# A change to a kernel

A Trainium2 kernel in raw Bass. Each change is traced through the code before it is run; then its result is given, and at the end why.

## The inputs

The reference program's inputs, by name, type and shape:

~~~text
x: float32 [8, 256, 128]
ctx_768: float32 [8, 512, 96]
mask_BxS2_bf1: bool [8, 512]
g_xattn: float32 [4]
g_ffn: float32 [4]
L0_xattn_Wq: float32 [128, 128]
L0_xattn_bq: float32 [128]
L0_xattn_Wk: float32 [96, 128]
L0_xattn_bk: float32 [128]
L0_xattn_Wv: float32 [96, 128]
L0_xattn_bv: float32 [128]
L0_xattn_Wo: float32 [128, 128]
L0_xattn_bo: float32 [128]
L0_ffn_W_exp: float32 [128, 512]
L0_ffn_b_exp: float32 [512]
L0_ffn_up_weights: float32 [9, 256, 2, 2]
L0_ffn_up_bias: float32 [512]
L0_ffn_down_weights: float32 [9, 256, 2, 2]
L0_ffn_W_con: float32 [512, 128]
L0_ffn_b_con: float32 [128]
L0_ffn_down_bias: float32 [128]
L1_xattn_Wq: float32 [128, 1024]
L1_xattn_Wk: float32 [96, 1024]
L1_xattn_Wv: float32 [96, 1024]
L1_xattn_Wo: float32 [1024, 128]
L1_xattn_bo: float32 [128]
L1_xattn_q_down: float32 [128, 32]
L1_xattn_q_up: float32 [32, 1024]
L1_xattn_q_alpha: float32 [1]
L1_xattn_k_down: float32 [96, 32]
L1_xattn_k_up: float32 [32, 1024]
L1_xattn_k_alpha: float32 [1]
L1_xattn_v_down: float32 [96, 32]
L1_xattn_v_up: float32 [32, 1024]
L1_xattn_v_alpha: float32 [1]
L1_xattn_o_down: float32 [1024, 32]
L1_xattn_o_up: float32 [32, 128]
L1_xattn_o_alpha: float32 [1]
L1_xattn_Wk_ipa: float32 [96, 1024]
L1_xattn_Wv_ipa: float32 [96, 1024]
L1_ffn_w_router: float32 [128, 8]
L1_ffn_w_up: float32 [7, 128, 512]
L1_ffn_w_gate: float32 [7, 128, 512]
L1_ffn_w_down: float32 [7, 512, 128]
L1_ffn_ws_up: float32 [128, 512]
L1_ffn_ws_gate: float32 [128, 512]
L1_ffn_ws_down: float32 [512, 128]
L2_xattn_Wq: float32 [128, 1024]
L2_xattn_Wk: float32 [96, 1024]
L2_xattn_Wv: float32 [96, 1024]
L2_xattn_Wo: float32 [1024, 128]
L2_xattn_bo: float32 [128]
L2_ffn_col_emb: float32 [16, 128]
L2_ffn_gate_w1: float32 [128, 64]
L2_ffn_gate_b1: float32 [64]
L2_ffn_gate_w2: float32 [64, 16]
L2_ffn_gate_b2: float32 [16]
L2_ffn_W_cols: float32 [16, 128, 32]
L2_ffn_b_cols: float32 [16, 32]
L2_ffn_proj_w: float32 [512, 128]
L2_ffn_proj_b: float32 [128]
L2_ffn_ln_g: float32 [128]
L2_ffn_ln_b: float32 [128]
L3_xattn_Wq: float32 [128, 128]
L3_xattn_Wk: float32 [96, 128]
L3_xattn_Wv: float32 [96, 128]
L3_xattn_Wo: float32 [128, 128]
L3_ffn_Wr: float32 [128, 8]
L3_ffn_br: float32 [8]
L3_ffn_W_up: float32 [4, 128, 341]
L3_ffn_b_up: float32 [4, 341]
L3_ffn_W_down: float32 [8, 341, 128]
L3_ffn_b_down: float32 [8, 128]
~~~

## The kernel

This version passes the check below. Parts that the changes do not touch are left out, as marked.

~~~python
from contextlib import ExitStack
import numpy as np
import concourse.bass as bass
from concourse import mybir
ALU = mybir.AluOpType
ACT = mybir.ActivationFunctionType
AXX = mybir.AxisListType.X
F32 = mybir.dt.float32
F16 = mybir.dt.float16
BF16 = mybir.dt.bfloat16
U8 = mybir.dt.uint8
U32 = mybir.dt.uint32
I32 = mybir.dt.int32
P = 128
B, SQ, D = 8, 256, 128
SK, DC = 512, 96
QT = SQ // P
KC = SK // P
NT = B * QT
HEADS = 16
HG = 4
NG = HEADS // HG
EPS = 1e-5
CLAMP = 10000.0
IPA = 4
RANK = 32
HIDE_ROW, HIDE_KEY = 30000.0, -30000.0
W_SCALE = 64.0
SHIFT_K = 64.0
MASK_Q, MASK_K = 60000.0, 60000.0
SEMAPHORES = []
def alloc(nc, ctx, name):
    def sb(n, shape, dt=F32):
        return ctx.enter_context(nc.sbuf_tensor(f"{name}_{n}", shape, dt))
    def ps(n, shape, dt=F32):
        return ctx.enter_context(nc.psum_tensor(f"{name}_{n}", shape, dt))
    def sem(n):
        SEMAPHORES.append(nc.alloc_semaphore(f"{name}_{n}"))
        return SEMAPHORES[-1]
# ... lines 40 to 50 left out
    def __init__(self, name, clip, bias, mask, out_bias, gate, opening_fill, step_fill):
        self.opening_fill, self.step_fill = opening_fill, step_fill
        self.name, self.clip, self.bias, self.mask, self.out_bias, self.gate = name, clip, bias, mask, out_bias, gate
        self.dh = D // HEADS
        self.scale = self.dh ** -0.5
        self.shift_k = MASK_K if mask else 1.0
        self.turns = {}
        for key in self.bank_order():
            self.turns[key] = len(self.turns)
# ... lines 60 to 80 left out
def narrow_attention(nc, sh, dram, res, const, folding=None):
    x_res, gates = res
    ident, identh, ones, eps, dense = const
# ... lines 84 to 86 left out
        sb, ps, sem = alloc(nc, ctx, sh.name)
# ... lines 88 to 95 left out
        xn, xnT = sb("xn", [P, QT, D]), sb("xnT", [P, SQ])
# ... lines 97 to 110 left out
        bank = ps("bank", [P, 512])
        loaded, preset, stats_ready, rstd_ready = sem("loaded"), sem("preset"), sem("stats_ready"), sem("rstd_ready")
        zeroed = sem("zeroed")
# ... lines 114 to 130 left out
        block = ctx.enter_context(nc.Block())
        loads = [(wk[0:DC, :], dram["Wk"]), (wv[0:DC, :], dram["Wv"])]
# ... lines 133 to 473 left out
PAIRS = HEADS // 2
# ... lines 475 to 479 left out
    def __init__(self, name, ipa, gate):
        self.name, self.ipa, self.gate = name, ipa, gate
        self.scale = 64 ** -0.5
        self.keys = SK - IPA if ipa else SK
        self.turns, self.hi_turns = {}, {}
        for n in self.steps():
            for key in self.mid_uses(n) + self.end_uses(n):
                self.turns[key] = len(self.turns)
                if key[0] in ("K", "Q", "XT"):
                    self.hi_turns[key] = len(self.hi_turns)
# ... lines 490 to 503 left out
        b, at = divmod(n, PAIRS)
# ... lines 505 to 510 left out
        if at in (3, 4) and 0 <= b - 1 < B:
# ... lines 512 to 515 left out
def wide_attention(nc, sh, dram, res, const):
    x_res, gates = res
    ident, identh, ones, eps = const
    ipa = sh.ipa
    inner = HEADS * 64
    with ExitStack() as ctx:
        sb, ps, sem = alloc(nc, ctx, sh.name)
# ... lines 523 to 525 left out
        wq_pair, wk_pair, wv_pair = ([sb(f"{n}_{part}", [P, inner], F16) for part in ("hi", "lo")]
                                     for n in ("wq", "wk", "wv"))
# ... lines 528 to 530 left out
        ctx_hi, ctx_lo = ([sb(f"ctx_{part}{i}", [P, SK], F16) for i in range(2)] for part in ("hi", "lo"))
        stats, mv = sb("stats", [P, NT, 6]), sb("mv", [P, NT, 2])
        lnv, rstd = sb("lnv", [P, NT]), sb("rstd", [P, NT])
        xn = sb("xn", [P, QT, D])
        xnT_hi, xnT_lo = sb("xnT_hi", [P, SQ], F16), sb("xnT_lo", [P, SQ], F16)
        k_hi, k_lo = ([sb(f"k_{part}{i}", [P, SK], F16) for i in range(8)] for part in ("hi", "lo"))
        q_hi, q_lo = ([sb(f"q_{part}{i}", [P, 2, SQ], F16) for i in range(4)] for part in ("hi", "lo"))
# ... lines 538 to 573 left out
        hi_ready = sem("hi_ready")
# ... lines 575 to 594 left out
        block = ctx.enter_context(nc.Block())
        loads = [(wk[0:DC, :], dram["Wk"]), (wq[:, :], dram["Wq"]), (wv[0:DC, :], dram["Wv"]),
                 (tail[:, :], dram["tail"]), (sel_sum[:, :, :], dram["sel_sum"]), (sel_r[:, :, :], dram["sel_r"]),
                 (wo[:, :, :], dram["Wo"].rearrange("(i p) n -> p i n", p=P)), (bo[:, :], dram["bo"].unsqueeze(0))]
# ... lines 599 to 919 left out
        def _(dve):
# ... lines 921 to 1004 left out
            if ipa:
# ... lines 1006 to 1024 left out
                for hh in range(2):
                    src = setup_ps(4 + hh)[:, 0:PAIRS * B * IPA].rearrange("p (i b t) -> p b i t", i=PAIRS, b=B)
                    dst = sel_w[:, :, :].rearrange("p b (i h t) -> p b i h t", i=PAIRS, h=2)
# ... lines 1028 to 1030 left out
                for hh in range(2):
                    for i in range(2):
                        dst = g_all[:, 8 * i:8 * i + 8, :].rearrange("p (a h) n -> p a h n", h=2)
# ... lines 1034 to 1039 left out
            for n in sh.steps():
# ... lines 1041 to 1046 left out
                    take(key)
                if at == 6 and 1 <= b + 2 < B:
                    normalise(b + 2)
                if ipa and at == 6 and 0 <= b < B:
# ... lines 1051 to 1057 stand in the diff
        stats, mv = sb("stats", [P, NT, 6]), sb("mv", [P, NT, 2])
        lnv, rstd = sb("lnv", [P, NT]), sb("rstd", [P, NT])
        turned = [ps(f"turned{i}", [P, 4, P]) for i in range(2)]
        loaded = sem("loaded")
# ... lines 1062 to 1064 left out
        turned_ready = sem("turned_ready")
        xnT_ready = sem("xnT_ready")
        with nc.Block() as block:
            @block.sync
# ... lines 1069 to 1074 stand in the diff
            def _(dve):
                for t in range(NT):
                    ins = dve.bn_stats(stats[:, t, :], x_res[:, t, :])
                ins.then_inc(stats_ready, 1)
                dve.wait_ge(stats_ready, 1)
                for t in range(NT):
                    ins = dve.bn_aggr(mv[:, t, :], stats[:, t, :])
                ins.then_inc(stats_ready, 1)
                dve.wait_ge(rstd_ready, 2)
                for t in range(NT):
                    ins = dve.tensor_scalar(xn[:, t, :], x_res[:, t, :], mv[:, t, 0:1], rstd[:, t:t + 1],
                                            ALU.subtract, ALU.mult)
                    if t % 4 == 3:
                        ins.then_inc(xn_ready, 1)
            @block.scalar
            def _(act):
                act.wait_ge(stats_ready, 2)
                act.activation(lnv[:, :], mv[:, :, 1], ACT.Ln, bias=eps[:, 0:1]).then_inc(rstd_ready, 1)
                act.wait_ge(rstd_ready, 1)
                act.activation(rstd[:, :], lnv[:, :], ACT.Exp, scale=-0.5).then_inc(rstd_ready, 1)
                for k in range(NT // 4):
                    act.wait_ge(turned_ready, k + 1)
                    act.copy(xnT[:, k * 512:(k + 1) * 512], turned[k % 2][:, :, :].rearrange("p t n -> p (t n)"))\
                       .then_inc(xnT_ready, 1)
            @block.tensor
            def _(pe):
                for k in range(NT // 4):
                    pe.wait_ge(xn_ready, k + 1)
                    if k >= 2:
                        pe.wait_ge(xnT_ready, k - 1)
                    for t in range(4):
                        ins = pe.transpose(turned[k % 2][:, t, :], xn[:, 4 * k + t, :], ident[:, :])
                    ins.then_inc(turned_ready, 1)
TB = 512
TT = TB // P
def mlp(nc, name, x_res, xnT, ones, func, jobs, scale=1.0):
    split = isinstance(xnT, tuple)
# ... lines 1112 to 1115 left out
    with ExitStack() as ctx:
        sb, ps, sem = alloc(nc, ctx, name + "m")
        chunks = max(len(j["up"]) for j in jobs)
        hid = [[sb(f"hid{i}_{c}", [P, TB]) for c in range(chunks)] for i in range(2)]
        sg = [sb(f"sg{i}", [P, TB]) for i in range(2)] if gated else None
        up_ps = [ps(f"up{i}", [P, TB]) for i in range(2)]
        gate_ps = [ps(f"gate{i}", [P, TB]) for i in range(2)] if gated else None
        down_ps = [ps(f"down{i}", [P, TT, D]) for i in range(2)]
        up_ready = sem("up_ready")
        sg_ready = sem("sg_ready")
# ... lines 1126 to 1232 left out
    hidden, stages = 512, 9
    matrix_ops, row_ops = 2 * 9 * 6, 9 * 6
    def __init__(self, nc, ctx, name, w):
        sb, _, sem = alloc(nc, ctx, name)
        hidden, stages = self.hidden, self.stages
        self.w = w
        self.w_exp, self.w_conT, self.b_exp = sb("w_exp", [P, hidden]), sb("w_conT", [P, hidden]), sb("b_exp", [1, hidden])
        self.up_bias, self.rows = sb("up_bias", [1, hidden]), sb("rows", [1, 2, D])
        self.up, self.down = sb("up", [P, stages, 1024]), sb("down", [P, stages, 1024])
        self.t = sb("t", [P, 4, hidden // 2])
        self.t_row = sb("t_row", [1, 4, hidden // 2])
        self.loaded = sem("loaded")
        self.matrix_step, self.row_step = sem("matrix_step"), sem("row_step")
    def load(self, act):
        w = self.w
        loads = [(self.w_exp[:, :], w["W_exp"]), (self.w_conT[:, :], w["W_conT"]), (self.b_exp[:, :], w["b_exp"].unsqueeze(0)),
                 (self.up_bias[:, :], w["up_bias"].unsqueeze(0)), (self.rows[:, 0, :], w["b_con"].unsqueeze(0)),
                 (self.rows[:, 1, :], w["down_bias"].unsqueeze(0))]
        for dst, src in ((self.up, w["up_weights"]), (self.down, w["down_weights"])):
            for n in range(self.stages):
                loads.append((dst[:, n, :], src[n].rearrange("k o i -> (k o i)").partition_broadcast(P)))
        for dst, src in loads:
# ... lines 1255 to 1259 left out
        first, second = divmod(which, 2)
        part = [t[:, i, :].rearrange("p (b s) -> p b s", s=n) for i in range(4)]
# ... lines 1262 to 1271 left out
        ins = eng.tensor_tensor(v[:, :, second, :], part[2 * second], part[2 * second + 1], ALU.add)
# ... lines 1273 to 1289 left out
def butterfly_ffn(nc, name, x_res, gates, const, ready):
    ident, _, _, _, ones, _ = const
    with ExitStack() as ctx:
        sb, ps, sem = alloc(nc, ctx, name)
        xn, xnT = sb("xn", [P, NT, D]), sb("xnT", [P, NT * P])
# ... lines 1295 to 1297 left out
        with ExitStack() as c2:
            _, ps, sem = alloc(nc, c2, name + "b")
            turned, column = ps("turned", [P, 4, D]), ps("column", [P, 4])
            turned_ready = sem("turned_ready")
            with nc.Block() as block:
                @block.vector
                def _(dve):
                    dve.wait_ge(turned_ready, 1)
                    dve.tensor_copy(w_con[:, :, :], turned[:, :, :])
                    dve.tensor_copy(bias[:, :], column[:, :])
                @block.tensor
                def _(pe):
                    for c in range(4):
                        at = slice(c * P, (c + 1) * P)
                        pe.matmul(column[:, c:c + 1], ready.b_exp[0:1, at], ones[0:1, 0:1], start=True, stop=False)
                        pe.matmul(column[:, c:c + 1], ready.up_bias[0:1, at], ones[0:1, 0:1], start=False, stop=True)
                    for c in range(4):
                        ins = pe.transpose(turned[:, c, :], ready.w_conT[:, c * P:(c + 1) * P], ident[:, :])
                    ins.then_inc(turned_ready, 1)
# ... lines 1317 to 1398 stand in the diff
    hidden = cols * neurons
    with ExitStack() as ctx:
        sb, ps, sem = alloc(nc, ctx, name)
        xn, xnT = sb("xn", [P, NT, D]), sb("xnT", [P, NT * P])
# ... lines 1403 to 1407 left out
        iota = sb("iota", [P, cols])
        weight = sb("weight", [P, NT, cols])
# ... lines 1410 to 1417 left out
        with ExitStack() as c2:
            sb2, ps, sem = alloc(nc, c2, name + "r")
# ... lines 1420 to 1425 left out
            gate_ps, sim_ps, ce_ps = ps("gate_ps", [P, NT, cols]), ps("sim_ps", [P, NT, cols]), ps("ce_ps", [P, cols])
            step, reci = sem("step"), sem("reci")
            act_step = sem("act_step")
            hg_ready, hg_done = sem("hg_ready"), sem("hg_done")
            gate_ready, ce_ready, sim_ready = sem("gate_ready"), sem("ce_ready"), sem("sim_ready")
# ... lines 1431 to 1451 left out
                def _(act):
                    act.wait_ge(step, 4)
                    act.activation(norm[:, :], n2[:, :], ACT.Sqrt)
                    act.activation(ce_n[:, :], ce_n[:, :], ACT.Sqrt).then_inc(act_step, 1)
                    for k in range(4):
                        act.wait_ge(hg_ready, k + 1)
                        act.activation(hg[:, k * 512:(k + 1) * 512], hg_ps[k % 2][:, :], ACT.Gelu, bias=b1[:, 0:1])\
                           .then_inc(hg_done, 1)
                    act.wait_ge(gate_ready, 1)
                    act.activation(sig[:, :, :], gate_ps[:, :, :], ACT.Sigmoid).then_inc(act_step, 1)
                    act.wait_ge(step, 11)
                    act.activation(e[:, :, :], z[:, :, :], ACT.Exp).then_inc(act_step, 1)
                @block.vector
                def _(dve):
                    def over(a):
                        return a[:, :].unsqueeze(2).broadcast_to([P, NT, cols])
# ... lines 1468 to 1516 left out
            up_ready = sem("up_ready")
# ... lines 1518 to 1520 left out
            hT_ready = sem("hT_ready")
            y_ready = sem("y_ready")
            y_done = sem("y_done")
            step, rstd_ready = sem("step"), sem("rstd_ready")
# ... lines 1525 to 1558 left out
                    def hidden_values(t):
                        act.wait_ge(up_ready, t + 1)
                        act.activation(hc[t % 2][:, :, :], up_ps[t % 2][:, :].rearrange("p (c n) -> p c n", c=cols), ACT.Gelu)\
                           .then_inc(hc_ready, 1)
# ... lines 1563 to 1610 left out
def choice_ffn(nc, name, x_res, gates, const, io, w):
    ident, _, _, _, ones, _ = const
# ... lines 1613 to 1616 left out
    with ExitStack() as ctx:
        sb, ps, sem = alloc(nc, ctx, name)
        xn, xnT = sb("xn", [P, NT, D]), sb("xnT", [P, NT * P])
        wr, br = sb("wr", [P, experts]), sb("br", [1, experts])
        wu, bu = sb("wu", [P, groups, width]), sb("bu", [P, 3, groups])
        wu_hi, wu_lo = sb("wu_hi", [P, groups, width], F16), sb("wu_lo", [P, groups, width], F16)
        x_hi, x_lo = sb("x_hi", [P, NT * P], F16), sb("x_lo", [P, NT * P], F16)
        wd, bd = sb("wd", [P, experts, 3, D]), sb("bd", [1, experts, D])
        same, before, masks = sb("same", [P, P]), sb("before", [P, P]), sb("masks", [P, rounds * tries], U32)
        weight = sb("weight", [P, experts, NT])
        loads = [(wr[:, :], w["Wr"]), (br[:, :], w["br"].unsqueeze(0)), (wu[:, :, :], w["W_up"].rearrange("g p f -> p g f")),
                 (bd[:, :, :], w["b_down"].unsqueeze(0)), (same[:, :], io["c_same"]), (before[:, :], io["c_before"]),
                 (masks[:, :], io["c_masks"])]
        for c, (at, n) in enumerate(spans):
# ... lines 1631 to 1633 left out
        with ExitStack() as c2:
            sb2, ps, sem = alloc(nc, c2, name + "r")
            logits, turned = ps("logits", [P, NT, experts]), ps("turned", [P, P])
# ... lines 1637 to 1647 left out
            step, e_ready, late = sem("step"), sem("e_ready"), sem("late")
# ... lines 1649 to 1651 left out
            hi_ready = sem("hi_ready")
            with nc.Block() as block:
                @block.gpsimd
                def _(pool):
                    pool.wait_ge(hi_ready, 1)
                    pool.tensor_tensor(x_lo[:, :], xnT[:, :], x_hi[:, :], ALU.subtract)
# ... lines 1658 to 1674 left out
                def _(act):
                    act.copy(x_hi[:, :], xnT[:, :]).then_inc(hi_ready, 1)
                    act.activation(wu_hi[:, :, :], wu[:, :, :], ACT.Copy, scale=W_SCALE).then_inc(hi_ready, 1)
                    act.wait_ge(step, 2)
                    act.activation(e[:, :, :], z[:, :, :], ACT.Exp).then_inc(e_ready, 1)
                @block.vector
                def _(dve):
                    def over(a):
                        return a[:, :].unsqueeze(2).broadcast_to([P, NT, experts])
# ... lines 1684 to 1698 left out
                    with dve.Fori(0, rounds) as i:
# ... lines 1700 to 1712 left out
                        dve.tensor_reduce(least_f, held[:, :], AXX, ALU.max).then_inc(settled, 1)
                    dve.wait_ge(settled, rounds + 1)
                    dve.tensor_scalar(gt[:, :], p[:, :], least_f, None, ALU.is_gt, ALU.add, accum_out=n_gt[:, :]).then_inc(step, 1)
                    dve.tensor_scalar(eq[:, :], p[:, :], least_f, None, ALU.is_equal, ALU.add, accum_out=n_eq[:, :]).then_inc(step, 1)
                    dve.wait_ge(step, 7)
                    dve.tensor_tensor_scan(rank[:, :], ones[:, 0:P], eq[:, :], 0.0, ALU.mult, ALU.add).then_inc(step, 1)
                    dve.wait_ge(pe_step, 3)
                    dve.tensor_scalar(kept[:, :], count_ps[:, 1:2], -1.0, float(chosen), ALU.mult, ALU.add).then_inc(step, 1)
                    dve.wait_ge(step, 9)
                    dve.tensor_tensor(room[:, :], kept[:, :], count_ps[:, 2:3], ALU.subtract).then_inc(step, 1)
# ... lines 1723 to 1726 left out
                    dve.tensor_tensor(rank[:, :], over_it[:, :], gt[:, :], ALU.add).then_inc(late, 1)
# ... lines 1728 to 1732 left out
        jobs = []
        for g in range(groups):
            up = [((wu_hi[:, g, at:at + n], wu_lo[:, g, at:at + n]), None, bu[0:n, c, g:g + 1], n) for c, (at, n) in enumerate(spans)]
            jobs.append({"up": up, "down": [([wd[0:n, e, c, :] for c, (_, n) in enumerate(spans)], [bd[0:1, e, :]],
                                             weight[:, e, :]) for e in (2 * g, 2 * g + 1)]})
        mlp(nc, name, x_res, (x_hi, x_lo), ones, ACT.Silu, jobs, scale=1.0 / W_SCALE)
def program(nc, io, layers):
    SEMAPHORES.clear()
    with ExitStack() as ctx:
        sb, ps, sem = alloc(nc, ctx, "top")
        x_res = sb("x_res", [P, NT, D])
        gates = sb("gates", [P, 8])
        gates_in = sb("gates_in", [P, 8])
        ident, bsel, ones = sb("ident", [P, P]), sb("bsel", [P, P]), sb("ones", [P, SK])
        identb, identh = sb("identb", [P, P], BF16), sb("identh", [P, P], F16)
        cvec, eps = sb("cvec", [P, 2]), sb("eps", [P, 1])
# ... lines 1749 to 1756 stand in the diff
                for dst, src in ((x_res[:, :, :], io["x"].rearrange("b (t p) d -> p (b t) d", p=P)),
                                 (gates_in[:, 0:4], io["g_xattn"].partition_broadcast(P)),
                                 (gates_in[:, 4:8], io["g_ffn"].partition_broadcast(P)),
# ... lines 1760 to 1762 left out
                    sp.dma_start(dst, src).then_inc(loaded, 16)
                for name in ("L0x", "L3x"):
                    for what in "kq":
                        rows = io[f"scratch_{name}_{what}"].rearrange("(h s d) n -> s h d n", h=HEADS, s=4)[3]
                        tail = io[f"c_{name}_{what}_tail"].unsqueeze(0).broadcast_to(list(rows.shape))
                        sp.dma_start(rows, tail).then_inc(stored, 16)
# ... lines 1769 to 1774 stand in the diff
                act.activation(gates[:, :], gates_in[:, :], ACT.Tanh).then_inc(ready, 1)
            @block.vector
# ... lines 1777 to 1782 stand in the diff
                dve.tensor_copy(mask_f[:, :], mask_in[:, :]).then_inc(ready, 1)
                dve.wait_ge(ready, 2)
                dve.tensor_scalar(mask_h[:, :], mask_f[:, :], 1.0, MASK_K, ALU.subtract, ALU.mult).then_inc(ready, 2)
        const = (ident, identb, cvec, bsel, ones, eps)
# ... lines 1787 to 1830 left out
        with nc.Block() as block:
            @block.sync
            def _(sp):
                sp.dma_start(io["out"].rearrange("b (t p) d -> p (b t) d", p=P), x_res[:, :, :]).then_inc(stored, 16)
                sp.wait_ge(stored, 16)
def constants():
    row = np.arange(P)
    ctx_tail = {}
    for n, hidden in (("", 0), ("_ipa", IPA)):
# ... lines 1840 to 1856 left out
    for name, shift_k, mask_q in (("L0x", 1.0, 0.0), ("L3x", MASK_K, MASK_Q)):
        tails[f"c_{name}_k_tail"] = np.zeros((8, SK), np.float16)
        tails[f"c_{name}_k_tail"][1:3] = shift_k
        tails[f"c_{name}_q_tail"] = np.zeros((8, SQ), np.float16)
# ... lines 1861 to 1866 stand in the diff
            "c_same": (row[:, None] % 8 == row % 8).astype(np.float32),
            "c_before": ((row[:, None] % 8 == row % 8) & (row[:, None] < row)).astype(np.float32),
            "c_masks": np.tile((np.arange(1, 8, dtype=np.uint32) << np.arange(27, -1, -3, dtype=np.uint32)[:, None])
# ... lines 1870 to 1872 left out
def kernel(**inputs):
# ... lines 1874 to 1881 left out
    for layer in ("L0", "L3"):
        heads = np.asarray(arrays.pop(f"{layer}_xattn_Wo")).reshape(2, 2, HG, D // HEADS, D)
        rows = np.zeros((HG, 4, D // HEADS, 2, D), np.float32)
        rows[:, 0:2] = heads.transpose(2, 1, 3, 0, 4)
        arrays[f"{layer}_xattn_Wo_rows"] = rows.reshape(P, 2, D)
    arrays["L0_ffn_W_conT"] = np.ascontiguousarray(np.asarray(arrays.pop("L0_ffn_W_con")).T)
    arrays["L3_ffn_b_upT"] = np.ascontiguousarray(np.asarray(arrays.pop("L3_ffn_b_up")).T)
    arrays |= constants()
# ... lines 1890 to 1895 stand in the diff
        io[f"scratch_{name}_q"] = nc.dram_tensor(f"scratch_{name}_q", (32 * HEADS, SQ), F16).ap()
    io["out"] = nc.dram_tensor("out_x", (B, SQ, D), F32, kind="ExternalOutput").ap()
    program(nc, io, LAYERS)
    result = run_bass_kernel_spmd(nc, [{f"in_{n}": a for n, a in arrays.items()}], core_ids=[0])
    return result.results[0]["out_x"]
~~~

## The check

Each version is built for the chip and then run in the instruction-level simulator with its race detector on. The run must end, and the outputs must be finite and agree with the reference within bounds. A version can fail by a data race, a semaphore race, a deadlock, NaN or inf, wrong values, a read of memory that it has not written, or a refusal by the build. The simulator fills memory that was never written with NaN and refuses most reads of bytes that still belong to an earlier tile.

## Change 1, to the kernel above

~~~diff
--- before.py
+++ after.py
@@ -1051,7 +1051,7 @@
                     small_softmax(b)
                 if at == 1 and 1 <= b <= B:
                     invert(b - 1)
-def layernorm_all(nc, name, x_res, xn, xnT, const, loads):
+def layernorm_all(nc, name, x_res, xn, xnT, const, loads, later=()):
     ident, _, _, _, _, eps = const
     with ExitStack() as ctx:
         sb, ps, sem = alloc(nc, ctx, name + "n")
@@ -1069,6 +1069,8 @@
             def _(sp):
                 for dst, src in loads:
                     sp.dma_start(dst, src).then_inc(loaded, 16)
+                for dst, src, arrived in later:
+                    sp.dma_start(dst, src).then_inc(arrived, 16)
                 if loads:
                     sp.wait_ge(loaded, 16 * len(loads))
             @block.vector
@@ -1317,82 +1319,313 @@
         mlp(nc, name, x_res, xnT, ones, ACT.Gelu, [{
             "up": [(ready.w_exp[:, c * P:(c + 1) * P], None, bias[:, c:c + 1], P) for c in range(4)],
             "down": [([w_con[:, c, :] for c in range(4)], [ready.rows[0:1, 0, :], ready.rows[0:1, 1, :]], gates[:, 4:5])]}])
+ROUTED, TILES = 7, 22
+AHEAD = 12
+class Routed:
+    def __init__(self):
+        shared = [("shared", t) for t in range(NT)]
+        self.jobs = shared[:AHEAD] + [("routed", i) for i in range(TILES)] + shared[AHEAD:]
+        self.step_of = {job: s for s, job in enumerate(self.jobs)}
+    def routed_at(self, s):
+        return self.jobs[s][1] if 0 <= s < len(self.jobs) and self.jobs[s][0] == "routed" else None
+    def routed_upto(self, s):
+        return sum(kind == "routed" for kind, _ in self.jobs[:s + 1])
 def expert_ffn(nc, name, x_res, gates, const, io, w):
-    ones = const[4]
-    hidden, routed = 512, 7
+    ident, ones = const[0], const[4]
+    hidden = 512
+    sh = Routed()
+    jobs, steps = sh.jobs, len(sh.jobs)
     with ExitStack() as ctx:
         sb, ps, sem = alloc(nc, ctx, name)
         xn, xnT = sb("xn", [P, NT, D]), sb("xnT", [P, NT * P])
-        wu, wg = sb("wu", [P, routed + 1, hidden]), sb("wg", [P, routed + 1, hidden])
-        wd = sb("wd", [P, routed + 1, 4, D])
-        pairs = {n: [sb(f"{n}_{part}", [P, routed + 1, hidden], F16) for part in ("hi", "lo")] for n in ("wu", "wg")}
+        wu, wg = sb("wu", [P, ROUTED + 1, hidden]), sb("wg", [P, ROUTED + 1, hidden])
+        wd = sb("wd", [P, ROUTED + 1, 4, D])
+        wu_hi, wu_lo, wg_hi, wg_lo = (sb(n, [P, ROUTED + 1, hidden], F16) for n in ("wu_hi", "wu_lo", "wg_hi", "wg_lo"))
         x_hi, x_lo = sb("x_hi", [P, NT * P], F16), sb("x_lo", [P, NT * P], F16)
-        wr, iota = sb("wr", [P, 8]), sb("iota", [P, 8])
-        weight = sb("weight", [P, 8, NT])
-        layernorm_all(nc, name, x_res, xn, xnT, const, [
-            (wr[:, :], w["w_router"]), (iota[:, :], io["c_iota8"]),
-            (wu[:, 0:routed, :], w["w_up"].rearrange("e p n -> p e n")), (wu[:, routed, :], w["ws_up"]),
-            (wg[:, 0:routed, :], w["w_gate"].rearrange("e p n -> p e n")), (wg[:, routed, :], w["ws_gate"]),
-            (wd[:, routed, :, :], w["ws_down"].rearrange("(c p) n -> p c n", p=P))]
-            + [(wd[:, e, :, :], w["w_down"][e].rearrange("(c p) n -> p c n", p=P)) for e in range(routed)])
+        wr, iota, before = sb("wr", [P, 8]), sb("iota", [P, 8]), sb("before", [P, P])
+        seg, marks, tile_no = sb("seg", [P, 8, NT]), sb("marks", [P, NT]), sb("tile_no", [P, TILES])
+        router_loaded, shared_loaded, up_loaded, down_loaded = (
+            sem(n) for n in ("router_loaded", "shared_loaded", "up_loaded", "down_loaded"))
+        layernorm_all(nc, name, x_res, xn, xnT, const, [], [
+            (wr[:, :], w["w_router"], router_loaded), (iota[:, :], io["c_iota8"], router_loaded),
+            (before[:, :], io["c_earlier"], router_loaded), (seg[:, :, :], io["c_seg"], router_loaded),
+            (marks[:, :], io["c_marks"], router_loaded), (tile_no[:, :], io["c_tile_no"], router_loaded),
+            (wg[:, ROUTED, :], w["ws_gate"], shared_loaded), (wu[:, ROUTED, :], w["ws_up"], shared_loaded),
+            (wd[:, ROUTED, :, :], w["ws_down"].rearrange("(c p) n -> p c n", p=P), shared_loaded),
+            (wg[:, 0:ROUTED, :], w["w_gate"].rearrange("e p n -> p e n"), up_loaded),
+            (wu[:, 0:ROUTED, :], w["w_up"].rearrange("e p n -> p e n"), up_loaded)]
+            + [(wd[:, e, :, :], w["w_down"][e].rearrange("(c p) n -> p c n", p=P), down_loaded) for e in range(ROUTED)])
         with ExitStack() as c2:
             sb2, ps, sem = alloc(nc, c2, name + "r")
-            logits = ps("logits", [P, NT, 8])
-            top, p_top, first = sb2("top", [P, NT]), sb2("p_top", [P, NT]), sb2("first", [P, NT])
-            z, e, eq, at = (sb2(n, [P, NT, 8]) for n in ("z", "e", "eq", "at"))
-            logits_ready, e_ready, step = sem("logits_ready"), sem("e_ready"), sem("step")
-            hi_ready = sem("hi_ready")
+            top, p_top, first, slot_f, w_tok = (sb2(n, [P, NT]) for n in ("top", "p_top", "first", "slot_f", "w_tok"))
+            z, e, eq, at, pos = (sb2(n, [P, NT, 8]) for n in ("z", "e", "eq", "at", "pos"))
+            total, upto, excl, over = (sb2(n, [P, 8, NT]) for n in ("total", "upto", "excl", "over"))
+            used, ends, base = sb2("used", [P, 8]), sb2("ends", [P, 8]), sb2("base", [P, 8])
+            passed, of_tile = sb2("passed", [P, TILES, 6]), sb2("of_tile", [P, TILES])
+            expert_i = sb2("expert_i", [P, TILES], I32)
+            put_at, get_at = sb2("put_at", [P, NT], U32), sb2("get_at", [P, NT], U32)
+            xs, ys, yg = sb2("xs", [P, TILES, D]), sb2("ys", [P, TILES, D]), sb2("yg", [P, NT, D])
+            xt_hi, xt_lo = ([sb2(f"xt_{part}{i}", [P, P], F16) for i in range(3)] for part in ("hi", "lo"))
+            sg, h, hT = ([sb2(f"{n}{i}", [P, hidden]) for i in range(2)] for n in ("sg", "h", "hT"))
+            up_ps, gate_ps = ([ps(f"{n}{i}", [P, hidden]) for i in range(2)] for n in ("up", "gate"))
+            hT_ps, route_ps = ps("hT_ps", [P, 4, P]), ps("route_ps", [P, 4, P])
+            y_ps, xT_ps = ps("y_ps", [P, 512])[:, 0:D], ps("xT_ps", [P, 512])[:, 0:P]
+            logits, within, totals = (route_ps[:, i, :].rearrange("p (t e) -> p t e", e=8) for i in range(3))
+            logits_ready, e_ready, one_hot_ready, ranks_ready = (
+                sem(n) for n in ("logits_ready", "e_ready", "one_hot_ready", "ranks_ready"))
+            step, tiles_ready, slots_ready = sem("step"), sem("tiles_ready"), sem("slots_ready")
+            x_hi_ready, x_lo_ready, w_hi_ready, w_ready = (
+                sem(n) for n in ("x_hi_ready", "x_lo_ready", "w_hi_ready", "w_ready"))
+            put, y_stored = sem("put"), sem("y_stored")
+            xs_loaded = [sem(f"xs_loaded{i}") for i in range(2)]
+            got = [sem(f"got{i}") for i in range(4)]
+            xT_ready, xt_hi_ready, xt_ready = sem("xT_ready"), sem("xt_hi_ready"), sem("xt_ready")
+            gate_ready, up_ready, sg_ready, h_ready = (sem(n) for n in ("gate_ready", "up_ready", "sg_ready", "h_ready"))
+            hT_ready, hT_taken, y_ready, y_taken = (sem(n) for n in ("hT_ready", "hT_taken", "y_ready", "y_taken"))
+            half = TILES // 2
+            x_slots, y_slots = io["x_slots"], io["y_slots"]
             with nc.Block() as block:
+                @block.sync
+                def _(sp):
+                    sp.wait_ge(put, 16 * NT)
+                    for i in range(2):
+                        rows = x_slots[i * half * P:(i + 1) * half * P, :]
+                        sp.dma_start(xs[:, i * half:(i + 1) * half, :], rows.rearrange("(t p) d -> p t d", p=P))\
+                          .then_inc(xs_loaded[i], 16)
+                    for i in range(TILES):
+                        sp.wait_ge(y_taken, sh.step_of["routed", i] + 1)
+                        sp.dma_start(y_slots[i * P:(i + 1) * P, :], ys[:, i, :]).then_inc(y_stored, 16)
+                @block.gpsimd
+                def _(pool):
+                    for k in range(4):
+                        cols = slice(k * 512, (k + 1) * 512)
+                        pool.wait_ge(x_hi_ready, k + 1)
+                        pool.tensor_tensor(x_lo[:, cols], xnT[:, cols], x_hi[:, cols], ALU.subtract).then_inc(x_lo_ready, 1)
+                    pool.wait_ge(io["slots_cleared"], 32)
+                    pool.wait_ge(slots_ready, 2)
+                    for t in range(NT):
+                        pool.indirect_dma_start(x_slots, bass.IndirectOffsetOnAxis(ap=put_at[:, t:t + 1], axis=0), xn[:, t, :],
+                                                None).then_inc(put, 16)
+                    pool.wait_ge(y_stored, 16 * TILES)
+                    for t in range(NT):
+                        pool.indirect_dma_start(yg[:, t, :], None, y_slots,
+                                                bass.IndirectOffsetOnAxis(ap=get_at[:, t:t + 1], axis=0)).then_inc(got[t // 4], 16)
                 @block.tensor
                 def _(pe):
+                    def front(s):
+                        kind, i = jobs[s]
+                        if s >= 2:
+                            pe.wait_ge(h_ready, s - 1)
+                        if kind == "shared":
+                            pe.wait_ge(x_lo_ready, i // 4 + 1)
+                            pe.wait_ge(w_ready, 1)
+                            hi, lo = (x[:, i * P:(i + 1) * P] for x in (x_hi, x_lo))
+                            def of(pair):
+                                return pair[:, ROUTED, :]
+                        else:
+                            pe.wait_ge(xt_ready, i + 1)
+                            pe.wait_ge(w_ready, ROUTED + 1)
+                            hi, lo = xt_hi[i % 3][:, :], xt_lo[i % 3][:, :]
+                            def of(pair):
+                                return pair[:, bass.ds(expert[i], 1), :].rearrange("p a n -> p (a n)")
+                        for dst, w_hi, w_lo, done in ((gate_ps, wg_hi, wg_lo, gate_ready), (up_ps, wu_hi, wu_lo, up_ready)):
+                            pe.matmul(dst[s % 2][:, :], hi, of(w_lo), start=True, stop=False)
+                            pe.matmul(dst[s % 2][:, :], hi, of(w_hi), start=False, stop=False)
+                            pe.matmul(dst[s % 2][:, :], lo, of(w_hi), start=False, stop=True).then_inc(done, 1)
+                    def turn_hidden(s):
+                        pe.wait_ge(h_ready, s + 1)
+                        if s:
+                            pe.wait_ge(hT_taken, s)
+                        for c in range(4):
+                            ins = pe.transpose(hT_ps[:, c, :], h[s % 2][:, c * P:(c + 1) * P], ident[:, :])
+                        ins.then_inc(hT_ready, 1)
+                    def down(s):
+                        kind, i = jobs[s]
+                        pe.wait_ge(hT_taken, s + 1)
+                        if s:
+                            pe.wait_ge(y_taken, s)
+                        if kind == "routed":
+                            pe.wait_ge(down_loaded, 16 * ROUTED)
+                        for c in range(4):
+                            if kind == "shared":
+                                wdc = wd[:, ROUTED, c, :]
+                            else:
+                                wdc = wd[:, bass.ds(expert[i], 1), c, :].rearrange("p a n -> p (a n)")
+                            ins = pe.matmul(y_ps, hT[s % 2][:, c * P:(c + 1) * P], wdc, start=(c == 0), stop=(c == 3))
+                        ins.then_inc(y_ready, 1)
+                    def turn_tokens(i):
+                        if i == 0 or i == half:
+                            pe.wait_ge(xs_loaded[i // half], 16)
+                        if i:
+                            pe.wait_ge(xt_ready, i)
+                        pe.transpose(xT_ps, xs[:, i, :], ident[:, :]).then_inc(xT_ready, 1)
+                    expert = {}
+                    pe.wait_ge(router_loaded, 16 * 6)
                     for t in range(NT):
                         ins = pe.matmul(logits[:, t, :], xnT[:, t * P:(t + 1) * P], wr[:, :], start=True, stop=True)
                     ins.then_inc(logits_ready, 1)
+                    pe.wait_ge(shared_loaded, 16 * 3)
+                    for s in range(steps + 2):
+                        if s == 2:
+                            pe.wait_ge(one_hot_ready, 1)
+                            flat = eq[:, :, :].rearrange("p t e -> p (t e)")
+                            pe.matmul(route_ps[:, 2, :], ones[:, 0:P], flat, start=True, stop=True)
+                            pe.matmul(route_ps[:, 1, :], before[:, :], flat, start=True, stop=True).then_inc(ranks_ready, 1)
+                        ahead = sh.routed_at(s + 1)
+                        if ahead is not None:
+                            if ahead == 0:
+                                pe.wait_ge(tiles_ready, 1)
+                            expert[ahead] = pe.value_load(expert_i[0:1, ahead:ahead + 1], min_val=0, max_val=ROUTED - 1)
+                        if s < steps:
+                            front(s)
+                        ahead = sh.routed_at(s + 2)
+                        if ahead is not None:
+                            turn_tokens(ahead)
+                        if 1 <= s <= steps:
+                            turn_hidden(s - 1)
+                        if s >= 2:
+                            down(s - 2)
                 @block.scalar
                 def _(act):
-                    act.copy(x_hi[:, :], xnT[:, :]).then_inc(hi_ready, 1)
-                    for n in range(routed + 1):
-                        act.activation(pairs["wu"][0][:, n, :], wu[:, n, :], ACT.Copy, scale=W_SCALE)
-                        act.activation(pairs["wg"][0][:, n, :], wg[:, n, :], ACT.Copy, scale=W_SCALE).then_inc(hi_ready, 1)
-                        if n == 3:
-                            act.wait_ge(step, 2)
-                            act.activation(e[:, :, :], z[:, :, :], ACT.Exp).then_inc(e_ready, 1)
+                    def split(n):
+                        act.activation(wg_hi[:, n, :], wg[:, n, :], ACT.Copy, scale=W_SCALE)
+                        act.activation(wu_hi[:, n, :], wu[:, n, :], ACT.Copy, scale=W_SCALE).then_inc(w_hi_ready, 1)
+                    act.copy(x_hi[:, 0:512], xnT[:, 0:512]).then_inc(x_hi_ready, 1)
+                    act.wait_ge(shared_loaded, 16 * 3)
+                    split(ROUTED)
+                    for k in range(1, 4):
+                        act.copy(x_hi[:, k * 512:(k + 1) * 512], xnT[:, k * 512:(k + 1) * 512]).then_inc(x_hi_ready, 1)
+                    act.wait_ge(step, 2)
+                    act.activation(e[:, :, :], z[:, :, :], ACT.Exp).then_inc(e_ready, 1)
+                    for s in range(steps + 1):
+                        if s < steps:
+                            act.wait_ge(gate_ready, s + 1)
+                            if s >= 2:
+                                act.wait_ge(h_ready, s - 1)
+                            act.activation(sg[s % 2][:, :], gate_ps[s % 2][:, :], ACT.Silu, scale=1.0 / W_SCALE).then_inc(sg_ready, 1)
+                        ahead = sh.routed_at(s + 2)
+                        if ahead is not None:
+                            act.wait_ge(xT_ready, ahead + 1)
+                            if ahead >= 3:
+                                act.wait_ge(up_ready, sh.step_of["routed", ahead - 3] + 1)
+                            act.copy(xt_hi[ahead % 3][:, :], xT_ps).then_inc(xt_hi_ready, 1)
+                        if s >= 1:
+                            act.wait_ge(hT_ready, s)
+                            if s >= 3:
+                                act.wait_ge(y_ready, s - 2)
+                            act.copy(hT[(s - 1) % 2][:, :], hT_ps[:, :, :].rearrange("p c n -> p (c n)")).then_inc(hT_taken, 1)
+                        if 3 <= s < 3 + ROUTED:
+                            if s == 3:
+                                act.wait_ge(up_loaded, 16 * 2)
+                            split(s - 3)
                 @block.vector
                 def _(dve):
-                    def over(a):
+                    def over_experts(a):
                         return a[:, :].unsqueeze(2).broadcast_to([P, NT, 8])
-                    dve.wait_ge(logits_ready, 1)
-                    dve.tensor_reduce(top[:, :], logits[:, :, :], AXX, ALU.max).then_inc(step, 1)
-                    dve.wait_ge(step, 1)
-                    dve.tensor_tensor(z[:, :, :], logits[:, :, :], over(top), ALU.subtract).then_inc(step, 1)
-                    dve.wait_ge(hi_ready, 1)
-                    dve.tensor_tensor(x_lo[:, :], xnT[:, :], x_hi[:, :], ALU.subtract)
-                    for n in range(routed + 1):
-                        dve.wait_ge(hi_ready, n + 2)
-                        for m, src in (("wu", wu), ("wg", wg)):
-                            dve.scalar_tensor_tensor(pairs[m][1][:, n, :], src[:, n, :], W_SCALE, pairs[m][0][:, n, :],
-                                                     ALU.mult, ALU.subtract)
-                    dve.wait_ge(e_ready, 1)
-                    dve.reduce_sum(p_top[:, :], e[:, :, :], AXX).then_inc(step, 1)
-                    dve.tensor_tensor(eq[:, :, :], logits[:, :, :], over(top), ALU.is_equal).then_inc(step, 1)
-                    dve.wait_ge(step, 4)
-                    dve.scalar_tensor_tensor(at[:, :, :], eq[:, :, :], -100.0,
-                                             iota[:, :].unsqueeze(1).broadcast_to([P, NT, 8]), ALU.mult, ALU.add).then_inc(step, 1)
-                    dve.wait_ge(step, 5)
-                    dve.tensor_reduce(first[:, :], at[:, :, :], AXX, ALU.min).then_inc(step, 1)
-                    dve.reciprocal(top[:, :], p_top[:, :]).then_inc(step, 1)
-                    dve.wait_ge(step, 7)
-                    dve.tensor_tensor(eq[:, :, :], at[:, :, :], over(first), ALU.is_equal).then_inc(step, 1)
-                    dve.tensor_scalar(p_top[:, :], top[:, :], gates[:, 5:6], 2.0, ALU.mult, ALU.mult).then_inc(step, 1)
-                    dve.wait_ge(step, 9)
-                    dve.tensor_tensor(weight[:, :, :].rearrange("p e t -> p t e"), eq[:, :, :], over(p_top), ALU.mult)
-        jobs = []
-        for e in range(routed + 1):
-            up = [tuple(tuple(part[:, e, c * P:(c + 1) * P] for part in pairs[n]) for n in ("wu", "wg")) + (None, P)
-                  for c in range(4)]
-            col = weight[:, e, :] if e < routed else gates[:, 5:6]
-            jobs.append({"up": up, "down": [([wd[:, e, c, :] for c in range(4)], [], col)]})
-        mlp(nc, name, x_res, (x_hi, x_lo), ones, ACT.Silu, jobs, scale=1.0 / W_SCALE)
+                    def split(n, k):
+                        dve.wait_ge(w_hi_ready, k)
+                        for src, hi, lo in ((wg, wg_hi, wg_lo), (wu, wu_hi, wu_lo)):
+                            ins = dve.scalar_tensor_tensor(lo[:, n, :], src[:, n, :], W_SCALE, hi[:, n, :], ALU.mult, ALU.subtract)
+                        ins.then_inc(w_ready, 1)
+                    def hidden_values(s):
+                        dve.wait_ge(sg_ready, s + 1)
+                        dve.wait_ge(up_ready, s + 1)
+                        if s >= 2:
+                            dve.wait_ge(hT_ready, s - 1)
+                        dve.scalar_tensor_tensor(h[s % 2][:, :], up_ps[s % 2][:, :], 1.0 / W_SCALE, sg[s % 2][:, :],
+                                                 ALU.mult, ALU.mult).then_inc(h_ready, 1)
+                    def take(s):
+                        kind, i = jobs[s]
+                        dve.wait_ge(y_ready, s + 1)
+                        if kind == "shared":
+                            dve.scalar_tensor_tensor(x_res[:, i, :], y_ps, gates[:, 5:6], x_res[:, i, :],
+                                                     ALU.mult, ALU.add).then_inc(y_taken, 1)
+                        else:
+                            dve.tensor_copy(ys[:, i, :], y_ps).then_inc(y_taken, 1)
+                    def choose():
+                        dve.wait_ge(logits_ready, 1)
+                        dve.tensor_reduce(top[:, :], logits, AXX, ALU.max).then_inc(step, 1)
+                        dve.wait_ge(step, 1)
+                        dve.tensor_tensor(z[:, :, :], logits, over_experts(top), ALU.subtract).then_inc(step, 1)
+                        dve.tensor_tensor(eq[:, :, :], logits, over_experts(top), ALU.is_equal).then_inc(step, 1)
+                        dve.wait_ge(step, 3)
+                        dve.scalar_tensor_tensor(at[:, :, :], eq[:, :, :], -100.0,
+                                                 iota[:, :].unsqueeze(1).broadcast_to([P, NT, 8]), ALU.mult, ALU.add).then_inc(step, 1)
+                        dve.wait_ge(step, 4)
+                        dve.tensor_reduce(first[:, :], at[:, :, :], AXX, ALU.min).then_inc(step, 1)
+                        dve.wait_ge(step, 5)
+                        dve.tensor_tensor(eq[:, :, :], at[:, :, :], over_experts(first), ALU.is_equal).then_inc(one_hot_ready, 1)
+                    def place():
+                        dve.wait_ge(ranks_ready, 1)
+                        dve.tensor_copy(total[:, :, :], totals.rearrange("p t e -> p e t")).then_inc(step, 1)
+                        dve.wait_ge(step, 6)
+                        flat = [a[:, :, :].rearrange("p e t -> p (e t)") for a in (upto, seg, total)]
+                        dve.tensor_tensor_scan(*flat, 0.0, ALU.mult, ALU.add).then_inc(step, 1)
+                        dve.wait_ge(step, 7)
+                        dve.tensor_tensor(excl[:, :, :], upto[:, :, :], total[:, :, :], ALU.subtract)
+                        dve.tensor_tensor(over[:, :, :], upto[:, :, NT - 1:NT].broadcast_to([P, 8, NT]),
+                                          marks[:, :].unsqueeze(1).broadcast_to([P, 8, NT]), ALU.is_gt).then_inc(step, 1)
+                        dve.wait_ge(step, 8)
+                        dve.reduce_sum(used[:, :], over[:, :, :], AXX).then_inc(step, 1)
+                        dve.wait_ge(step, 9)
+                        dve.tensor_tensor_scan(ends[:, :], ones[:, 0:8], used[:, :], 0.0, ALU.mult, ALU.add).then_inc(step, 1)
+                        dve.wait_ge(step, 10)
+                        dve.tensor_tensor(used[:, :], ends[:, :], used[:, :], ALU.subtract).then_inc(step, 1)
+                        dve.tensor_tensor(passed[:, :, :], tile_no[:, :].unsqueeze(2).broadcast_to([P, TILES, 6]),
+                                          ends[:, 0:6].unsqueeze(1).broadcast_to([P, TILES, 6]), ALU.is_ge).then_inc(step, 1)
+                        dve.wait_ge(step, 11)
+                        dve.tensor_scalar(base[:, 0:ROUTED], used[:, 0:ROUTED], float(P), None, ALU.mult)
+                        dve.tensor_tensor(pos[:, :, :], within, excl[:, :, :].rearrange("p e t -> p t e"), ALU.add).then_inc(step, 1)
+                        dve.wait_ge(step, 13)
+                        dve.tensor_tensor(at[:, :, :], pos[:, :, :], base[:, :].unsqueeze(1).broadcast_to([P, NT, 8]), ALU.add)\
+                           .then_inc(step, 1)
+                        dve.wait_ge(step, 14)
+                        dve.tensor_tensor(pos[:, :, :], at[:, :, :], eq[:, :, :], ALU.mult).then_inc(step, 1)
+                        dve.wait_ge(step, 15)
+                        dve.reduce_sum(slot_f[:, :], pos[:, :, :], AXX).then_inc(step, 1)
+                        dve.reduce_sum(of_tile[:, :], passed[:, :, :], AXX).then_inc(step, 1)
+                        dve.wait_ge(step, 16)
+                        dve.tensor_copy(put_at[:, :], slot_f[:, :]).then_inc(slots_ready, 1)
+                        dve.tensor_scalar(get_at[:, :], slot_f[:, :], float(TILES * P), None, ALU.min).then_inc(slots_ready, 1)
+                        dve.wait_ge(step, 17)
+                        dve.tensor_copy(expert_i[:, :], of_tile[:, :]).then_inc(tiles_ready, 1)
+                    def weigh():
+                        dve.wait_ge(e_ready, 1)
+                        dve.reduce_sum(p_top[:, :], e[:, :, :], AXX).then_inc(step, 1)
+                        dve.wait_ge(step, 18)
+                        dve.reciprocal(top[:, :], p_top[:, :]).then_inc(step, 1)
+                        dve.wait_ge(step, 19)
+                        dve.tensor_scalar(p_top[:, :], top[:, :], gates[:, 5:6], 2.0, ALU.mult, ALU.mult).then_inc(step, 1)
+                        dve.wait_ge(step, 20)
+                        dve.scalar_tensor_tensor(w_tok[:, :], first[:, :], ROUTED - 100.5, p_top[:, :], ALU.is_lt, ALU.mult)\
+                           .then_inc(step, 1)
+                    dve.memset(base[:, ROUTED:8], float(TILES * P))
+                    dve.wait_ge(router_loaded, 16 * 6)
+                    choose()
+                    split(ROUTED, 1)
+                    hidden_values(0)
+                    hidden_values(1)
+                    place()
+                    for s in range(steps + 2):
+                        if 2 <= s < steps:
+                            hidden_values(s)
+                        ahead = sh.routed_at(s + 2)
+                        if ahead is not None:
+                            dve.wait_ge(xt_hi_ready, ahead + 1)
+                            dve.tensor_tensor(xt_lo[ahead % 3][:, :], xT_ps, xt_hi[ahead % 3][:, :], ALU.subtract)\
+                               .then_inc(xt_ready, 1)
+                        if s >= 2:
+                            take(s - 2)
+                        if s == 2:
+                            weigh()
+                        if 3 <= s < 3 + ROUTED:
+                            split(s - 3, s - 1)
+                    dve.wait_ge(step, 21)
+                    dve.wait_ge(y_taken, steps)
+                    for t in range(NT):
+                        if t % 4 == 0:
+                            dve.wait_ge(got[t // 4], 16 * 4)
+                        dve.scalar_tensor_tensor(x_res[:, t, :], yg[:, t, :], w_tok[:, t:t + 1], x_res[:, t, :], ALU.mult, ALU.add)
 def column_ffn(nc, name, x_res, gates, const, io, w):
     ident, _, _, _, ones, eps = const
     cols, neurons, gate_dim = 16, 32, 64
@@ -1749,8 +1982,11 @@
         mask_in, mask_f = sb("mask_in", [B, SK], U8), sb("mask_f", [B, SK])
         mask_h = sb("mask_h", [B, SK], F16)
         dense = sb("dense", [P, SK], F16)
+        zeros = sb("zeros", [P, D])
         loaded, ready, stored = sem("loaded"), sem("ready"), sem("stored")
         mask_rows = io["scratch_mask"]
+        zeroed, slots_cleared = sem("zeroed"), sem("slots_cleared")
+        io = io | {"slots_cleared": slots_cleared}
         with nc.Block() as block:
             @block.sync
             def _(sp):
@@ -1769,6 +2005,10 @@
                 sp.wait_ge(ready, 4)
                 sp.dma_start(mask_rows, mask_h[:, :]).then_inc(stored, 16)
                 sp.wait_ge(stored, 5 * 16)
+                sp.wait_ge(zeroed, 1)
+                rows = io["x_slots"][0:TILES * P, :].rearrange("(t p) d -> p t d", p=P)
+                sp.dma_start(rows, zeros[:, :].unsqueeze(1).broadcast_to([P, TILES, D])).then_inc(slots_cleared, 16)
+                sp.dma_start(io["y_slots"][TILES * P:TILES * P + 1, :], zeros[0:1, :]).then_inc(slots_cleared, 16)
             @block.scalar
             def _(act):
                 act.wait_ge(loaded, 7 * 16)
@@ -1777,6 +2017,7 @@
             def _(dve):
                 dve.memset(ones[:, :], 1.0)
                 dve.memset(dense[:, :], 1.0)
+                dve.memset(zeros[:, :], 0.0).then_inc(zeroed, 1)
                 dve.memset(eps[:, :], EPS)
                 dve.wait_ge(loaded, 7 * 16)
                 dve.tensor_copy(identb[:, :], identh[:, :])
@@ -1861,6 +2102,10 @@
         tails[f"c_{name}_q_tail"][0] = mask_q
     return {"c_tail": ctx_tail[""], "c_tail_ipa": ctx_tail["_ipa"], "c_sel_sum": sel_sum, "c_sel_r": sel_r, "c_sel": sel, "c_bsel": bsel,
             "c_ident": np.eye(P, dtype=np.float32),
+            "c_earlier": (row[:, None] < row).astype(np.float32),
+            "c_seg": np.tile((np.arange(NT) > 0).astype(np.float32), (P, 8, 1)),
+            "c_marks": np.tile(np.arange(NT, dtype=np.float32) * P, (P, 1)),
+            "c_tile_no": np.tile(np.arange(TILES, dtype=np.float32), (P, 1)),
             "c_iota8": np.tile(np.arange(8, dtype=np.float32), (P, 1)),
             "c_iota16": np.tile(np.arange(16, dtype=np.float32), (P, 1)),
             "c_identh": np.eye(P, dtype=np.float16),
@@ -1890,6 +2135,8 @@
     io = {n: nc.dram_tensor(f"in_{n}", a.shape, mybir.dt.from_np(a.dtype), kind="ExternalInput").ap()
           for n, a in arrays.items()}
     io["scratch_mask"] = nc.dram_tensor("scratch_mask", (B, SK), F16).ap()
+    io["x_slots"] = nc.dram_tensor("x_slots", (TILES * P + NT * P, D), F32).ap()
+    io["y_slots"] = nc.dram_tensor("y_slots", (TILES * P + 1, D), F32).ap()
     io["scratch_g"] = nc.dram_tensor("scratch_g", (64, B, D), F32).ap()
     for name in ("L0x", "L3x"):
         io[f"scratch_{name}_k"] = nc.dram_tensor(f"scratch_{name}_k", (32 * HEADS, SK), F16).ap()
~~~

### Trace

1. Hunks in order.
 - `layernorm_all` gains `later`, DMAs with their own semaphores, not waited there.
 - `expert_ffn` is rewritten: 38 jobs, DRAM slot tables `x_slots` and `y_slots`, eight PSUM tensors, and a pipeline over all five engines.
 - `program` gains `zeros`, `zeroed`, `slots_cleared` and two clearing DMAs, plus one memset.
 - `constants` gains `c_earlier`, `c_seg`, `c_marks`, `c_tile_no`.
 - `kernel` declares `x_slots` with 2816+2048 rows and `y_slots` with 2817 rows.

2. Late loads. `router_loaded` gets wr, iota, before, seg, marks, tile_no: 6 DMAs, awaited at `16 * 6` by PE and DVE. `shared_loaded` gets 3 and is awaited at 48 by PE and ACT. `up_loaded` gets 2, awaited at 32 by ACT. `down_loaded` gets 7, awaited at 112 by PE. Every wait takes the full total, which the Trainium skill's DMA page requires before bytes count as landed. DVE reads wg/wu only after `w_hi_ready`, which ACT raises after its own load wait. With `loads=[]` nothing waits on `loaded`.

3. PSUM. up0, up1, gate0, gate1, hT_ps, route_ps, y_ps, xT_ps each hold 2 KiB: eight banks, exactly full. Layernorm's two are released with its stack. Whether `program` holds a top-level PSUM tensor stands in unprinted lines. SBUF: the outer tensors sum to about 107.7 KB (xn and xnT 16384, wu/wg 32768, wd 16384, halves 32768, x halves 8192, small 1240). The inner ones sum to about 50.4 KB (xs/ys 22528, yg 8192, sg/h/hT 12288, xt 1536, rest near 5.9 KB). With roughly 17 KB of top-level tensors this is near 175 KB, far below 208 KiB.

4. Routing arithmetic. `logits` is [P,16,8] in route_ps. Top is taken, eq is the tie mask, `at = -100*eq + iota`, its minimum is -100+e, and eq becomes one-hot. `before[k,m]` is 1 for k<m, so the matmul gives the count of earlier partitions; the ones matmul gives per-tile totals. `seg` is 0 at t=0, so the scan restarts per expert. `excl` plus `within` is the rank. `used` counts marks below the total, hence ceil(n/128); n=0 gives 0, n=128 gives 1, n=129 gives 2. Can seven experts exceed 22 tiles? Worst is 16+7-1=22, so they fit.

5. The eighth choice. `base[:, 7]` is 2816, and ranks reach 2047, so rows end at 4863 inside 4864. `get_at` is capped at 2816, the last row of y_slots, which the prologue zeroes. Its weight is cut by `first < -93.5`: e=6 gives -94, true; e=7 gives -93, false. Tiles past the last use get expert 6, within `max_val`. No padding row is unwritten: x_slots rows 0..2815 are cleared before puts.

6. DVE counter `step`. top 1, z 2, eq 3, at 4, first 5; total 6, scan 7, over 8, used 9, ends 10, used 11, passed 12, pos 13, at 14, pos 15, slot_f 16, of_tile 17; weigh 18, 19, 20, 21. Is `excl`, without an increment, safe? It precedes `over` on the same engine, the wait at 8 covers it, and its reader comes after 11. `base` columns 0..6 precede `pos`, covered by the wait at 13; the memset of column 7 is older still. of_tile reads `passed` (12) after the wait at 15. `eq`'s last write has only `one_hot_ready`; DVE's next read follows `ranks_ready`, which PE raises after waiting for it. ACT's wait at 2 covers z.

7. route_ps bank. Can PE's count matmuls meet DVE's logits reads? PE waits `one_hot_ready` at s=2, and all logits reads precede that. DVE reads counts only after `ranks_ready`, on the second matmul. Both matmuls use `start=True` on different columns; clearing bits leaves the data, per the Trainium skill's PSUM page, and neither accumulates further.

8. Startup. ACT: x_hi piece 0, shared split (w_hi 1), other pieces, exp after step 2. Pool: x_lo pieces. DVE: choose, split (w_ready 1), hidden 0 and 1, place. PE: front(0), front(1), turn_hidden(0) needing h 1, then s=2 `one_hot_ready`. DVE's place needs ranks from PE s=2, reached before DVE hidden(2). PE's front(2) needs h_ready 1; turn_hidden(1) needs h 2 and hT_taken 1, which ACT gives at s=1. No cycle forms.

9. Middle trip s=12 (routed 0). At s=10 PE does turn_tokens(0) after `xs_loaded[0]`; ACT copies xt_hi, DVE subtracts after `xt_hi_ready`, raising xt_ready 1. DVE and ACT reads of xT_ps are therefore ordered, and the next transpose waits xt_ready. At s=11 value_load(0) follows `tiles_ready`. front(12) waits xt_ready 1 and w_ready 8: one shared split plus n=0..6 at s=3..9 with k=s-1=2..8, matching w_hi_ready. xt slot i%3: ahead=3 waits up_ready 13, the last reader of job 12, already issued at PE s=12 while this is s=13.

10. Rings of two. front(s) waits h_ready s-1, so job s-2 has left gate and up. sg waits the same. h waits hT_ready s-1. hT for job s-1 waits y_ready s-2, meaning job s-3's down. hT_ps waits hT_taken s, y_ps waits y_taken s. Last trips: s=38 does turn_hidden(37), down(36); s=39 does down(37). ACT's range(39) reaches hT(37); DVE's range(40) takes 37. Totals of 38 agree.

11. DRAM traffic. Pool waits `slots_cleared` 32 from two DMAs and `slots_ready` 2, so both index tensors exist. Sixteen scatters have unique rows, as ranks are distinct, so none overlap. SP waits put 256 before reading. Each ys tile is stored after its `y_taken`; Pool waits y_stored 352 before gathers. Each `got` collects four DMAs and is awaited at 64. DVE waits step 21 and y_taken 38 before the final adds, so shared writes of x_res are done. `zeros` has `zeroed` before its DMA and lives in the top scope.

12. Operand rules. Each DVE instruction has at most one PSUM tensor; Pool touches no PSUM; DVE and ACT write no PSUM. The matmuls pair F16 with F16 or F32 with F32, N at most 512. Dynamic slices use a loaded register on a free dimension. Whether 22 `value_load` results fit PE's registers the Trainium skill does not say. Semaphores grow by about twenty; of the 256 on the core some are reserved, and how lines 1787 to 1830 recycle or clear them (`slots_cleared` must survive) is not printed.

13. Weighing. No printed line yields a fault. The riskiest new access is the load of `xs` from scattered rows of `x_slots`, closed by `sp.wait_ge(put, 16 * NT)` behind `pool.wait_ge(io["slots_cleared"], 32)`. What remains is builder limits on registers or semaphores and the race detector's view of indirect writes. The forecast is that the version should pass.

Verdict before the run: it passes the check (chance of passing: 78 in 100).

### Result

The version passed the check. It also gave the right result on a Trainium2 chip.

## Why change 1 passed

A near version failed with a data race:

~~~text
PsumBankConflict: PSUM bank conflict (core 0): PE WRITE(L1fr_y_ps) and the earlier DVE READ(L1fr_y_ps) both use PSUM bank 5, partitions 0-31, and nothing orders them: the earlier instruction is DVE instruction #1021 and engine PE is only synchronized with DVE instructions through #1020.
[cut]
~~~

From that version to this one (the hunks that bear on the fault; 2 others are left out):

~~~diff
--- before.py
+++ after.py
@@ -1369,5 +1369,6 @@
             sg, h, hT = ([sb2(f"{n}{i}", [P, hidden]) for i in range(2)] for n in ("sg", "h", "hT"))
             up_ps, gate_ps = ([ps(f"{n}{i}", [P, hidden]) for i in range(2)] for n in ("up", "gate"))
-            hT_ps, y_ps, xT_ps, route_ps = (ps(n, [P, 4, P]) for n in ("hT_ps", "y_ps", "xT_ps", "route_ps"))
+            hT_ps, route_ps = ps("hT_ps", [P, 4, P]), ps("route_ps", [P, 4, P])
+            y_ps, xT_ps = ps("y_ps", [P, 512])[:, 0:D], ps("xT_ps", [P, 512])[:, 0:P]
             logits, within, totals = (route_ps[:, i, :].rearrange("p (t e) -> p t e", e=8) for i in range(3))
             logits_ready, e_ready, one_hot_ready, ranks_ready = (
@@ -1442,6 +1443,6 @@
                         kind, i = jobs[s]
                         pe.wait_ge(hT_taken, s + 1)
-                        if s >= 4:
-                            pe.wait_ge(y_taken, s - 3)
+                        if s:
+                            pe.wait_ge(y_taken, s)
                         if kind == "routed":
                             pe.wait_ge(down_loaded, 16 * ROUTED)
@@ -1451,12 +1452,12 @@
                             else:
                                 wdc = wd[:, bass.ds(expert[i], 1), c, :].rearrange("p a n -> p (a n)")
-                            ins = pe.matmul(y_ps[:, s % 4, :], hT[s % 2][:, c * P:(c + 1) * P], wdc, start=(c == 0), stop=(c == 3))
+                            ins = pe.matmul(y_ps, hT[s % 2][:, c * P:(c + 1) * P], wdc, start=(c == 0), stop=(c == 3))
                         ins.then_inc(y_ready, 1)
                     def turn_tokens(i):
                         if i == 0 or i == half:
                             pe.wait_ge(xs_loaded[i // half], 16)
-                        if i >= 4:
-                            pe.wait_ge(xt_ready, i - 3)
-                        pe.transpose(xT_ps[:, i % 4, :], xs[:, i, :], ident[:, :]).then_inc(xT_ready, 1)
+                        if i:
+                            pe.wait_ge(xt_ready, i)
+                        pe.transpose(xT_ps, xs[:, i, :], ident[:, :]).then_inc(xT_ready, 1)
                     expert = {}
                     pe.wait_ge(router_loaded, 16 * 6)
@@ -1538,8 +1539,8 @@
                         dve.wait_ge(y_ready, s + 1)
                         if kind == "shared":
-                            dve.scalar_tensor_tensor(x_res[:, i, :], y_ps[:, s % 4, :], gates[:, 5:6], x_res[:, i, :],
+                            dve.scalar_tensor_tensor(x_res[:, i, :], y_ps, gates[:, 5:6], x_res[:, i, :],
                                                      ALU.mult, ALU.add).then_inc(y_taken, 1)
                         else:
-                            dve.tensor_copy(ys[:, i, :], y_ps[:, s % 4, :]).then_inc(y_taken, 1)
+                            dve.tensor_copy(ys[:, i, :], y_ps).then_inc(y_taken, 1)
                     def choose():
                         dve.wait_ge(logits_ready, 1)
~~~

The easiest place to break is `y_ps`, which PE writes for each job and DVE must drain before PE writes the next. It fills one bank. `down(s)` runs `if s: pe.wait_ge(y_taken, s)`, and `take` raises `y_taken` once per job, so jobs 0 to s-1 have been read before PE writes again. `xT_ps` is kept the same way: `pe.wait_ge(xt_ready, i)` follows DVE's subtract, which itself waits for ACT's copy through `xt_hi_ready`.

The near version cut `y_ps` into four 512-byte slots, `y_ps[:, s % 4, :]`, all in one 2 KiB bank, and waited only `y_taken, s - 3` from s = 4. That protects the slot's bytes. PE could still write one slot while DVE read another. The message says this: PE WRITE and DVE READ of `L1fr_y_ps`, both in bank 5, partitions 0-31, with PE synchronised one DVE instruction short. The four-slot `xT_ps` had the same looseness; no message names it, so its failure is likely but not run.

The deciding rule is in the Trainium skill's PSUM page: two engines must be kept apart by bank and 32-partition quadrant, not by address. On the chip such an overlap raises `PSUM_COLLISION`. The near version was not run there.

The trace in hindsight. The forecast was right. Steps 9 and 10 decided it, with "the next transpose waits xt_ready" and "y_ps waits y_taken s"; both counts hold, though neither step says that the bank, not the bytes, is what the waits must cover. Step 13 ranks the `xs` load above them as riskiest.

Step 12's "about twenty" more semaphores is a guess: the printed change adds 36 and drops four, and those of the removed `mlp` call are partly left out. Steps 3 and 12 rest on left-out lines for top-level PSUM and semaphore clearing. The pass settles the doubts on PSUM space, registers for 22 `value_load` results, semaphores, and the detector's view of the indirect writes; the right chip result supports the routing as well.

To carry over. When a change rings several slots inside one PSUM tensor between PE and DVE or ACT, check whether the slots share a bank and a 32-partition quadrant; if they do, PE's wait must cover the latest read of any slot there, not just the last read of the slot being reused.
